# Vector engine's period for the attention scores: placement of the waits around the row-maximum reductions, and initialisation of the maxima buffer

A Trainium2 kernel in raw Bass, reviewed for correctness before it was run.

## The reference

~~~python
import numpy as np
import jax
import jax.numpy as jnp
def _softmax(x, axis=-1):
    return jax.nn.softmax(x, axis=axis)
def _gelu(x):
    return jax.nn.gelu(x, approximate=True)
def _silu(x):
    return jax.nn.silu(x)
def _sigmoid(x):
    return jax.nn.sigmoid(x)
def _layernorm(x, axis=-1, eps=1e-05):
    m = jnp.mean(x, axis=axis, keepdims=True)
    v = jnp.var(x, axis=axis, keepdims=True)
    return (x - m) / jnp.sqrt(v + eps)
def _scatter_add(tgt, idx, src, axis=0):
    return tgt.at[idx].add(src)
def _segment_sum(src, seg, n):
    return jax.ops.segment_sum(src, seg, n)
kernel_name = 'mk_seq_postln_d1_jaxref_r8_d5901f'
def setup_inputs(seed: int=0):
    np.random.seed(seed)
    _w = jnp.asarray
    def _L0_attn_setup():
        import jax, jax.numpy as jnp
        import numpy as np
        import math
        B, T, C = (2, 256, 256)
        NH, L = (16, 128)
        key = jax.random.key(seed)
        ks = jax.random.split(key, 7)
        s = 0.02
        return {'x': jax.random.normal(ks[0], (B, T, C), dtype=jnp.float32), 'W_lat': jax.random.normal(ks[1], (C, L), dtype=jnp.float32) * s, 'b_lat': jnp.zeros((L,), dtype=jnp.float32), 'W_d': jax.random.normal(ks[2], (C, NH * L), dtype=jnp.float32) * s, 'b_d': jnp.zeros((NH * L,), dtype=jnp.float32), 'W_proj': jax.random.normal(ks[3], (NH * L, C), dtype=jnp.float32) * s, 'b_proj': jnp.zeros((C,), dtype=jnp.float32)}
    _L0_attn_in = _L0_attn_setup()
    def _L0_ffn_setup():
        import jax, jax.numpy as jnp
        import numpy as np
        B, S, D, DFF = (4, 512, 256, 1024)
        CAPACITY_FACTOR = 0.5
        K = int(CAPACITY_FACTOR * S)
        key = jax.random.key(seed)
        ks = jax.random.split(key, 5)
        hidden_states = jax.random.normal(ks[0], (B, S, D), dtype=jnp.float32)
        router_weight = jax.random.normal(ks[1], (D,), dtype=jnp.float32) * 0.02
        router_bias = jnp.zeros((1,), dtype=jnp.float32)
        w1 = jax.random.normal(ks[2], (D, DFF), dtype=jnp.float32) * (1.0 / np.sqrt(D))
        b1 = jnp.zeros((DFF,), dtype=jnp.float32)
        w2 = jax.random.normal(ks[3], (DFF, D), dtype=jnp.float32) * (1.0 / np.sqrt(DFF))
        b2 = jnp.zeros((D,), dtype=jnp.float32)
        return {'hidden_states': hidden_states, 'router_weight': router_weight, 'router_bias': router_bias, 'w1': w1, 'b1': b1, 'w2': w2, 'b2': b2}
    _L0_ffn_in = _L0_ffn_setup()
    _d = {'L0_attn_x': _L0_attn_in['x'], 'L0_attn_W_lat': _L0_attn_in['W_lat'], 'L0_attn_b_lat': _L0_attn_in['b_lat'], 'L0_attn_W_d': _L0_attn_in['W_d'], 'L0_attn_b_d': _L0_attn_in['b_d'], 'L0_attn_W_proj': _L0_attn_in['W_proj'], 'L0_attn_b_proj': _L0_attn_in['b_proj'], 'L0_ffn_router_weight': _L0_ffn_in['router_weight'], 'L0_ffn_router_bias': _L0_ffn_in['router_bias'], 'L0_ffn_w1': _L0_ffn_in['w1'], 'L0_ffn_b1': _L0_ffn_in['b1'], 'L0_ffn_w2': _L0_ffn_in['w2'], 'L0_ffn_b2': _L0_ffn_in['b2']}
    _x0 = _d['L0_attn_x']
    _d['L0_attn_x'] = jax.random.normal(jax.random.fold_in(jax.random.key(seed), 1), (2, 512, 256), dtype=_x0.dtype)
    del _x0
    return _d
def reference(L0_attn_x, L0_attn_W_lat, L0_attn_b_lat, L0_attn_W_d, L0_attn_b_d, L0_attn_W_proj, L0_attn_b_proj, L0_ffn_router_weight, L0_ffn_router_bias, L0_ffn_w1, L0_ffn_b1, L0_ffn_w2, L0_ffn_b2):
    def _L0_attn_ref(x, W_lat, b_lat, W_d, b_d, W_proj, b_proj):
        import jax, jax.numpy as jnp
        import numpy as np
        import math
        B, T, C = (2, 256, 256)
        NH, L = (16, 128)
        Bx, Tx, Cx = x.shape
        k = x @ W_lat + b_lat
        q = (x @ W_d + b_d).reshape(Bx, Tx, NH, L)
        q = jnp.transpose(q, (0, 2, 1, 3))
        scale = 1.0 / math.sqrt(L)
        att = jnp.einsum('bhtl,bsl->bhts', q, k) * scale
        causal = jnp.tril(jnp.ones((Tx, Tx), dtype=bool))
        att = jnp.where(causal[None, None], att, -jnp.inf)
        att = jax.nn.softmax(att, axis=-1)
        y = jnp.einsum('bhts,bsl->bhtl', att, k)
        y = jnp.transpose(y, (0, 2, 1, 3)).reshape(Bx, Tx, NH * L)
        return y @ W_proj + b_proj
    def _L0_ffn_ref(hidden_states, router_weight, router_bias, w1, b1, w2, b2):
        import jax, jax.numpy as jnp
        import numpy as np
        B, S, D, DFF = (4, 512, 256, 1024)
        CAPACITY_FACTOR = 0.5
        K = int(CAPACITY_FACTOR * S)
        b, s, d = hidden_states.shape
        scores = jnp.einsum('bsd,d->bs', hidden_states, router_weight) + router_bias[0]
        top_scores, indices = jax.lax.top_k(scores, K)
        weights = jax.nn.sigmoid(top_scores)
        selected = jnp.take_along_axis(hidden_states, indices[:, :, None], axis=1)
        h = jax.nn.gelu(jnp.einsum('bkd,df->bkf', selected, w1) + b1)
        processed = jnp.einsum('bkf,fd->bkd', h, w2) + b2
        weighted = processed * weights[:, :, None]
        flat = hidden_states.reshape(b * s, d)
        flat_idx = (indices + jnp.arange(b)[:, None] * s).reshape(-1)
        out = flat.at[flat_idx].add(weighted.reshape(b * K, d))
        return out.reshape(b, s, d)
    x = L0_attn_x
    x = _layernorm(x + _L0_attn_ref(x, L0_attn_W_lat, L0_attn_b_lat, L0_attn_W_d, L0_attn_b_d, L0_attn_W_proj, L0_attn_b_proj), axis=-1)
    x = _layernorm(x + _L0_ffn_ref(x, L0_ffn_router_weight, L0_ffn_router_bias, L0_ffn_w1, L0_ffn_b1, L0_ffn_w2, L0_ffn_b2), axis=-1)
    return x
_drawn_inputs = setup_inputs
def setup_inputs(seed=0):
    import zlib
    import numpy as np
    out = dict(_drawn_inputs(seed))
    spreads = {'L0_attn_b_lat': (0.0, 0.1),
     'L0_attn_b_d': (0.0, 2.0),
     'L0_attn_b_proj': (0.0, 0.1),
     'L0_ffn_b1': (0.0, 0.596),
     'L0_ffn_b2': (0.0, 0.411)}
    factors = {'L0_attn_W_d': 6.639}
    for name, (base, spread) in spreads.items():
        noise = np.random.default_rng([zlib.crc32(name.encode()), seed]).standard_normal(out[name].shape)
        drawn = base * np.exp(spread * noise) if base else spread * noise
        out[name] = jnp.asarray(drawn.astype(out[name].dtype))
    for name, factor in factors.items():
        out[name] = (out[name] * factor).astype(out[name].dtype)
    return out
~~~

## The kernel before

This version passed the check below.

Parts that the change does not touch are left out, as marked.

~~~python
import math
from contextlib import ExitStack
import concourse.bass as bass
from concourse import mybir
F32 = mybir.dt.float32
F32R = mybir.dt.float32r
BF16 = mybir.dt.bfloat16
ACT = mybir.ActivationFunctionType
ALU = mybir.AluOpType
P = 128
BATCH, SEQ, DIM = 2, 512, 256
HEADS, LAT = 16, 128
FFN = 1024
KEEP = SEQ // 2
TILES = SEQ // P
CH = DIM // P
FCH = FFN // P
RCH = KEEP // P
UNITS = BATCH * HEADS
SCALE = 1.0 / math.sqrt(LAT)
EPS = 1e-5
MASKED = -1.0e38
P_OFF = [P * (j * (j + 1) // 2) for j in range(TILES)]
P_COLS = P * TILES * (TILES + 1) // 2
PT_OFF = {2: 0, 1: 2 * P, 0: 5 * P}
PT_COLS = 9 * P
def mk_layer_kernel(nc, x, W_lat, b_lat, W_d, b_d, W_proj, b_proj, router_w, router_b,
                    w1, b1, w2, b2, out):
    with ExitStack() as top:
        def sb(name, shape, dt=F32, stack=top):
            return stack.enter_context(nc.sbuf_tensor(name, shape, dt))
        def sem(name):
            return top.enter_context(nc.semaphore(name))
        x1 = sb("x1", [P, BATCH * TILES, DIM])
        W2_AT = CH * FFN
        WF_COLS = W2_AT + FCH * DIM
# ... lines 37 to 45 left out
        B_LAT, B_ONE, BIASES = HEADS, HEADS + 1, HEADS + 1 + FCH
# ... lines 47 to 53 left out
        minus_half = sb("minus_half", [P, TILES])
        negmax = sb("negmax", [P, 2, TILES])
        sums = sb("sums", [P, 2, TILES])
        rinv = sb("rinv", [P, 2, TILES])
# ... lines 58 to 78 left out
        bank = [top.enter_context(nc.psum_tensor(f"bank{i}", [P, 512], F32)) for i in range(6)]
        ps_s3, ps_s2, ps_s10, ps_t0, ps_t1, ps_y = bank
        ps_q = ps_s3
        ps_out = top.enter_context(nc.psum_tensor("ps_out", [P, TILES, DIM], F32))
# ... lines 83 to 102 left out
        mask_done = sem("mask_done")
        scores_ready, negmax_done, exp_done, rinv_done = (
            sem(n) for n in ("scores_ready", "negmax_done", "exp_done", "rinv_done"))
        norm_act, norm_dve = sem("norm_act"), sem("norm_dve")
        pt_ready, pt_last_done, pt_hi_done, pt_lo_done = (
# ... lines 108 to 169 left out
        class Period:
# ... lines 171 to 174 left out
            def batch(self, k):
                return (self.fixed + k) // HEADS
            def place(self, k):
                return (self.fixed + k) % 2
            def use(self, k):
# ... lines 180 to 182 left out
        LOOPS = [(3, 5)]
        LAST = UNITS + 2
# ... lines 185 to 194 left out
        WAKING, AWAKE = 6, 3
        CONSTS = 6
        AT_OUT = HEADS + 1
        (AT_STATS, AT_VARIANCE, AT_APPLY, AT_SCORE, AT_TURN, AT_COMPARE, AT_COMPARE_2, AT_RANK,
         AT_SELECT, AT_SELECT_T) = range(AT_OUT + 1, AT_OUT + 11)
        WF_PERIODS = range(13, 29)
        WF_PART = WF_COLS // len(WF_PERIODS)
# ... lines 202 to 218 left out
        def _(sp):
            wd = W_d.rearrange("(c p) n -> p c n", p=P)
            def load_wd(unit, place, head):
                wait(sp, wd_split, unit - 1)
                sp.dma_start(wd_raw[place][:], wd[:, :, bass.ds(head * LAT, LAT)]).then_inc(wd_in[place], 16)
            def load_wp(unit, place, head):
                wait(sp, wp_split, unit - 1)
                sp.dma_start(wp_raw[place][:], W_proj[bass.ds(head * LAT, LAT), :]).then_inc(wp_in[place], 16)
            def load_x(b):
                for j in range(0, TILES, 2):
# ... lines 229 to 242 left out
            def period(at):
                if at.live(3) and at.fixed >= -1:
                    load_wd(at.p + 3, at.place(3), at.head(3))
                if at.live(0) and at.fixed >= 1:
                    load_wp(at.p, at.place(0), at.head(0))
                if at.fixed == 1:
                    sp.dma_start(wf_raw[:, 0:W2_AT].rearrange("p (c f) -> p c f", c=CH),
# ... lines 250 to 253 left out
            STORES = [(0, 0, 2), (0, 2, 4), (1, 0, 2), (1, 2, 3), (1, 3, 4)]
# ... lines 255 to 261 left out
        def _(pe):
# ... lines 263 to 315 left out
            def scores(at, js):
                p, b, s = at.p, at.batch(0), at.place(0)
                if at.fixed == b * HEADS:
                    pe.wait_ge(kT_split, b + 1)
                    pe.wait_ge(kT_done, b + 1)
                for j in js:
# ... lines 322 to 333 left out
                    if j != 1:
                        last.then_inc(scores_ready, 1)
            def turn(at, n):
                p, s = at.p, at.place(-1)
                tiles, dst, _, _ = turns[n]
                if n == 0:
# ... lines 340 to 352 left out
            def queries(at):
                b, s = at.batch(1), at.place(1)
                wait(pe, wd_split, at.p + 2)
                wait(pe, negmax_done, at.p * 4 + 1)
# ... lines 357 to 360 left out
            def project(at):
                b, s = at.batch(-2), at.place(-2)
                head = at.fixed - 2 - b * HEADS
                wait(pe, wp_split, at.p - 1)
# ... lines 365 to 529 left out
            rank_cols(1, ps_t0)
            rank_rows(1, ps_t1)
            gather(1)
            scatter(0)
            hidden(1, range(FCH))
            for r in range(RCH):
                net_out(1, r)
            scatter(1)
        @block.scalar
        def _(act):
            def split_queries(k, place, head):
                wait(act, q_ready, k + 1)
                wait(act, scores_ready, k * 3 - 3)
                bias = bias_cols[:, bass.ds(head, 1)]
                act.activation(qT_first[place][:, :], ps_q[:, 0:P], ACT.Identity, bias=bias,
                               scale=1.0).then_inc(q_first_done, 1)
                act.activation(qT_hi[place][:, P:], ps_q[:, P:], ACT.Identity, bias=bias,
                               scale=1.0).then_inc(q_hi_done, 1)
            def x_high(b):
                for c in range(CH):
                    act.wait_ge(x_turned, CH * b + c + 1)
                    act.copy(xT_hi[b][:, c, :], (ps_t0, ps_t1)[c][:, :]).then_inc(x_hi_done, 1)
            def kT_high(b):
                act.wait_ge(*((kT_done, b + 1) if b else (kT_ready, 1)))
                act.activation(kT_hi[b][:, :], ps_kT, ACT.Identity, bias=bias_cols[:, B_LAT:B_LAT + 1],
                               scale=1.0).then_inc(kT_hi_done, 1)
            def k_high(b):
                act.wait_ge(k_turned, b + 1)
                act.copy(k_last[b][:, :], ps_k[:, SEQ - P:]).then_inc(k_last_done, 1)
                act.copy(k_hi[b][:, :, :], ps_k[:, 0:SEQ - P].rearrange("p (j l) -> p j l", l=LAT)).then_inc(k_hi_done, 1)
            x_high(0)
            act.wait_ge(bias_done, 1)
            kT_high(0)
            split_queries(0, 0, 0)
            x_high(1)
            k_high(0)
            def exps(at, js):
                s = at.place(0)
                for j in js:
                    wait(act, negmax_done, at.p * 4 + 4 - j)
                    act.activation(p_tile(s, j), p_tile(s, j), ACT.Exp, bias=negmax[:, s, j:j + 1],
                                   scale=-1.0, accum_out=sums[:, s, j:j + 1]).then_inc(exp_done, 1)
            def turned(at, n):
                wait(act, pt_ready, at.p * 3 - 2 + n)
                if n == 2:
                    act.copy(pT_last[:, :], ps_t0[:, 0:P]).then_inc(pt_last_done, 1)
                act.copy(pT_hi[:, turns[n][3]], turns[n][2]).then_inc(pt_hi_done, 1)
            def period(at):
                p = at.p
                if at.live(-2):
                    wait(act, y_ready, p - 1)
                    wait(act, proj_done, p - 2)
                    act.copy(yT_hi[:, :], ps_y[:, :]).then_inc(y_hi_done, 1)
                if at.fixed - 1 == AT_TURN:
                    row_of_scores(0, ps_t1)
                if at.fixed - 1 == AT_RANK:
                    col_of_ranks(0, ps_t1)
                if at.fixed - 1 == AT_SELECT:
                    row_of_ranks(0, ps_t1)
                if at.fixed == 1:
                    k_high(1)
                if at.live(0):
                    exps(at, (3,))
                if at.live(-1):
                    wait(act, y_ready, p - 1)
                    turned(at, 0)
                    turned(at, 1)
                if at.fixed == UNITS:
                    act.wait_ge(consts, CONSTS)
                    act.activation(gelu_first[:, :], zero[:, 0:1], ACT.Gelu_apprx_tanh)
                    chosen(0)
                if at.live(0):
                    exps(at, (2,))
                if at.live(1) and at.fixed >= 0:
                    split_queries(p + 1, at.place(1), at.head(1))
                if at.live(-1):
                    turned(at, 2)
                if at.live(0):
                    exps(at, (1, 0))
                    wait(act, rinv_done, p + 1)
                    act.mul(p_tile(at.place(0), 3), p_tile(at.place(0), 3),
                            rinv[:, at.place(0), 3:4]).then_inc(norm_act, 1)
                if at.fixed == 0:
                    kT_high(1)
                if at.fixed in (AT_COMPARE_2, AT_RANK):
                    x1_high(0, at.fixed - AT_COMPARE_2)
            def x1_high(b, half):
                t = slice(b * TILES + 2 * half, b * TILES + 2 * half + 2)
                act.wait_ge(ln_done[b], 2 * half + 2)
                act.copy(x1_hi[:, t, :], x1[:, t, :]).then_inc(x1_hi_done[b], 1)
            def row_of_scores(b, src):
                act.wait_ge(score_turned[b], 1)
                if b:
                    act.wait_ge(compared[0], 3 * TILES - 1)
                act.copy(score_row[:, :], src[:, :]).then_inc(score_row_done[b], 1)
                act.activation(half_tanh[:, b, :], score[:, b, :], ACT.Tanh, bias=0.0, scale=0.5).then_inc(tanh_done[b], 1)
            def row_of_ranks(b, src):
                act.wait_ge(rank_row_ready[b], 1)
                if b:
                    act.wait_ge(selT_done[0], RCH)
                act.copy(rank_row[:, :], src[:, :]).then_inc(rank_row_done[b], 1)
            def col_of_ranks(b, src):
                act.wait_ge(rank_ready[b], 1)
                if b:
                    act.wait_ge(sel_done[0], TILES)
                    act.wait_ge(rank_row_ready[0], 1)
                act.copy(rank[:, :], src[:, 0:TILES]).then_inc(rank_done[b], 1)
            def gelu(b, f):
                act.wait_ge(hid_ready[b], f + 1)
                if b:
                    act.wait_ge(hid_split[0], f + 1)
                act.activation(hid[:, f, :], hidden_bank(f), ACT.Gelu_apprx_tanh,
                               bias=bias_cols[:, B_ONE + f:B_ONE + f + 1], scale=1.0).then_inc(gelu_done[b], 1)
            def hidden_high(b, f):
                act.wait_ge(gelu_done[b], f + 1)
                act.copy(hid_hi[:, b, f, :], hid[:, f, :]).then_inc(hid_hi_done[b], 1)
            def hidden_layer(b):
                for f in range(FCH):
                    gelu(b, f)
                    if f and not (b == 0 and f == 2):
                        hidden_high(b, f - 1)
                    if b == 0 and f == 1:
                        hidden_high(b, f)
                hidden_high(b, FCH - 1)
            def chosen(b):
                for c in range(CH):
                    act.wait_ge(gathered[b], c + 1)
                    act.copy(xs_hi[:, b, c, :], chosen_bank(c)).then_inc(xs_hi_done[b], 1)
            def net_high(b, r):
                act.wait_ge(net_ready[b], r + 1)
                act.copy(net_hi[:, b, r, :], net_bank(b, r)).then_inc(net_hi_done[b], 1)
            periods(act, period)
            hidden_layer(0)
            row_of_scores(1, ps_t0)
            for half in range(2):
                x1_high(1, half)
            net_high(0, 0)
            col_of_ranks(1, ps_t0)
            row_of_ranks(1, ps_t1)
            net_high(0, 1)
            chosen(1)
            hidden_layer(1)
            for r in range(RCH):
                net_high(1, r)
            for j in range(TILES):
                act.wait_ge(minus_mean_done, j // 2 + 1)
                act.activation(squared[:, j, :], x1[:, TILES + j, :], ACT.Square, bias=minus_mean[:, j:j + 1],
                               scale=1.0, accum_out=squares[:, j:j + 1]).then_inc(squares_done, 1)
        @block.vector
        def _(dve):
            def queries_low(k, place, head):
                wait(dve, q_hi_done, k + 1)
                dve.scalar_tensor_tensor(qT_lo[place][:, P:], ps_q[:, P:], bias_cols[:, bass.ds(head, 1)],
                                         qT_hi[place][:, P:].bitcast(F32), ALU.add, ALU.subtract).then_inc(q_lo_done, 1)
            dve.memset(still[:, :], 0.0).then_inc(still_filled, 1)
            def x_low(b, c):
                dve.wait_ge(x_hi_done, CH * b + c + 1)
                dve.tensor_tensor(xT_lo[b][:, c, :], (ps_t0, ps_t1)[c][:, :],
                                  xT_hi[b][:, c, :].bitcast(F32), ALU.subtract).then_inc(x_split, 1)
            def kT_bias(b):
                dve.wait_ge(kT_ready, b + 1)
                dve.tensor_scalar(kT[b][:, :], ps_kT, bias_cols[:, B_LAT:B_LAT + 1], None,
                                  ALU.add).then_inc(kT_done, 1)
            def kT_low(b):
                dve.wait_ge(kT_hi_done, b + 1)
                dve.scalar_tensor_tensor(kT_lo[b][:, :], ps_kT, bias_cols[:, B_LAT:B_LAT + 1],
                                         kT_hi[b][:, :].bitcast(F32), ALU.add, ALU.subtract).then_inc(kT_split, 1)
            def k_low(b):
                dve.wait_ge(k_hi_done, b + 1)
                dve.tensor_tensor(k_lo[b][:, :, :], ps_k[:, 0:SEQ - P].rearrange("p (j l) -> p j l", l=LAT),
                                  k_hi[b][:, :, :].bitcast(F32), ALU.subtract).then_inc(k_split, 1)
            dve.wait_ge(wlat_in, 16)
            dve.tensor_copy(wlat_hi[:], wlat_raw[:]).then_inc(wlat_hi_done, 1)
            dve.wait_ge(wlat_hi_done, 1)
            dve.tensor_tensor(wlat_lo[:], wlat_raw[:], wlat_hi[:].bitcast(F32), ALU.subtract).then_inc(wlat_split, 1)
            for c in range(CH):
                x_low(0, c)
            dve.wait_ge(bias_turned, 1)
            dve.tensor_copy(bias_cols[:, :], ps_s2[:, 0:BIASES]).then_inc(bias_done, 1)
            dve.wait_ge(bias_done, 1)
            kT_low(0)
            kT_bias(0)
            queries_low(0, 0, 0)
            x_low(1, 0)
            dve.wait_ge(mask_done, 1)
            def maxima(at, js):
                s = at.place(0)
                for j in js:
                    dve.tensor_tensor_reduce(p_tile(s, j), score_bank[j], mask_row[:, (TILES - 1 - j) * P:],
                                             -SCALE, -MASKED, ALU.add, ALU.min,
                                             accum_out=negmax[:, s, j:j + 1]).then_inc(negmax_done, 1)
            def turned(at, n):
                wait(dve, pt_hi_done, at.p * 3 - 2 + n)
                _, _, src, dst = turns[n]
                dve.tensor_tensor(pT_lo[:, dst], src, pT_hi[:, dst].bitcast(F32), ALU.subtract).then_inc(pt_lo_done, 1)
            def period(at):
                p = at.p
                if at.live(0):
                    wait(dve, scores_ready, p * 3 + 1)
                if at.live(0):
                    maxima(at, (3,))
                if at.live(-2):
                    wait(dve, y_hi_done, p - 1)
                    dve.tensor_tensor(yT_lo[:, :], ps_y[:, :], yT_hi[:, :].bitcast(F32),
                                      ALU.subtract).then_inc(y_lo_done, 1)
                if at.live(0):
                    wait(dve, scores_ready, p * 3 + 2)
                    maxima(at, (2,))
                early_piece(at)
                if at.live(-1):
                    turned(at, 0)
                    turned(at, 1)
                if at.live(0):
                    wait(dve, scores_ready, p * 3 + 3)
                if at.fixed == UNITS:
                    chosen_low(0)
                if at.live(0):
                    maxima(at, (1, 0))
                if at.fixed == 0:
                    x_low(1, 1)
                    k_low(0)
                if at.live(1) and at.fixed >= 0:
                    queries_low(p + 1, at.place(1), at.head(1))
                if at.fixed == 0:
                    kT_bias(1)
                if at.live(-1):
                    turned(at, 2)
                s = at.place(0)
                if at.live(0):
                    wait(dve, exp_done, p * 4 + 4)
                    dve.reciprocal(rinv[:, s, :], sums[:, s, :]).then_inc(rinv_done, 1)
                late_piece(at)
                if at.live(0):
                    wait(dve, rinv_done, p + 1)
                    for j in (2, 1, 0):
                        dve.tensor_scalar(p_tile(s, j), p_tile(s, j), rinv[:, s, j:j + 1], None,
                                          ALU.mult).then_inc(norm_dve, 1)
            def early_piece(at):
                if at.fixed == 1:
                    k_low(1)
                if at.fixed == AT_STATS:
                    take_out(0, 1)
                if at.fixed == AT_VARIANCE:
                    layernorm_stats(0, 0, 1)
                if at.fixed == AT_APPLY:
                    layernorm_apply(0, 0, 0)
                if at.fixed == AT_SCORE:
                    router_dots(0, 0)
                if at.fixed == AT_TURN:
                    router_scores(0)
                if at.fixed == AT_COMPARE:
                    compare(0, (0,))
                if at.fixed == AT_COMPARE_2:
                    compare(0, (2,))
                if at.fixed == AT_SELECT:
                    select(0, range(0, 2))
                if at.fixed == AT_SELECT_T:
                    select_turned(0, 0)
            def late_piece(at):
                if at.fixed == 1:
                    kT_low(1)
                if at.fixed == AT_OUT:
                    take_out(0, 0)
                if at.fixed == AT_STATS:
                    layernorm_stats(0, 0, 0)
                if at.fixed == AT_VARIANCE:
                    for half in range(2):
                        variance(0, 0, half)
                if at.fixed == AT_APPLY:
                    layernorm_apply(0, 0, 1)
                if at.fixed == AT_SCORE:
                    router_dots(0, 1)
                if at.fixed == AT_COMPARE:
                    compare(0, (1,))
                if at.fixed == AT_COMPARE_2:
                    compare(0, (3,))
                if at.fixed == AT_SELECT:
                    select(0, range(2, TILES))
                if at.fixed == AT_SELECT_T:
                    select_turned(0, 1)
                    weights(0)
            def take_out(b, half):
                dve.wait_ge(*((proj_half, 1) if b and half == 0 else (proj_done, (b + 1) * HEADS)))
                dve.wait_ge(x1_started, b + 1)
                t = slice(b * TILES + 2 * half, b * TILES + 2 * half + 2)
                dve.tensor_tensor(x1[:, t, :], ps_out[:, 2 * half:2 * half + 2, :], x1[:, t, :],
                                  ALU.add).then_inc(out_taken, 1)
            def layernorm_stats(b, which, half):
                k = which * BATCH + b
                tiles = range(2 * half, 2 * half + 2)
                if which == 0:
                    dve.wait_ge(out_taken, 2 * b + half + 1)
                for j in tiles:
                    if which:
                        dve.wait_ge(sum_done[b], j + 1)
                    dve.bn_stats(st[:, k, j, :], x1[:, b * TILES + j, :]).then_inc(stats_done[b], 1)
            def variance(b, which, half):
                k = which * BATCH + b
                for j in range(2 * half, 2 * half + 2):
                    dve.wait_ge(stats_done[b], which * TILES + j + 1)
                    dve.bn_aggr(mv[:, k, j, :], st[:, k, j, :]).then_inc(aggr_done[b], 1)
                dve.wait_ge(aggr_done[b], which * TILES + 2 * half + 2)
                t = slice(2 * half, 2 * half + 2)
                dve.tensor_scalar(ve[:, k, t], mv[:, k, t, 1], EPS, None, ALU.add).then_inc(var_done[b], 1)
            def layernorm_apply(b, which, half):
                k = which * BATCH + b
                dve.wait_ge(rstd_done[b], 2 * which + half + 1)
                for j in range(2 * half, 2 * half + 2):
                    r = x1[:, b * TILES + j, :]
                    dve.tensor_scalar(r, r, mv[:, k, j, 0:1], rstd[:, k, j:j + 1],
                                      ALU.subtract, ALU.mult).then_inc(ln_done[b], 1)
            def router_dots(b, half):
                if b == 0:
                    dve.wait_ge(consts, CONSTS)
                for j in range(2 * half, 2 * half + 2):
                    dve.wait_ge(ln_done[b], j + 1)
                    dve.scalar_tensor_tensor(sel[:, b * TILES + j, :], x1[:, b * TILES + j, :], 1.0,
                                             rw_all[:, :], ALU.mult, ALU.mult,
                                             accum_out=dots[:, b, j:j + 1]).then_inc(dots_done[b], 1)
            def router_scores(b):
                dve.wait_ge(dots_done[b], TILES)
                dve.tensor_scalar(score[:, b, :], dots[:, b, :], rb_all[:, 0:1], None, ALU.add).then_inc(score_done[b], 1)
            def compare(b, tiles):
                dve.wait_ge(score_row_done[b], 1)
                if b:
                    dve.wait_ge(rank_ready[0], 1)
                for t in tiles:
                    mine, own = score[:, b, t:t + 1], (t + 1) * P
                    dve.tensor_scalar(beats[:, t, 0:own], score_row[:, 0:own], mine, None,
                                      ALU.is_lt).then_inc(compared[b], 1)
                    if own < SEQ:
                        dve.tensor_scalar(beats[:, t, own:], score_row[:, own:], mine, None,
                                          ALU.is_le).then_inc(compared[b], 1)
                    dve.scalar_tensor_tensor(ties[:, t, :], score_row[:, t * P:own], mine, earlier[:, :],
                                             ALU.is_equal, ALU.mult).then_inc(compared[b], 1)
            def select(b, tiles):
                dve.wait_ge(rank_done[b], 1)
                for j in tiles:
                    dve.tensor_scalar(sel[:, b * TILES + j, :], iota_row[:, :], rank[:, j:j + 1], None,
                                      ALU.is_equal).then_inc(sel_done[b], 1)
            def select_turned(b, q):
                dve.wait_ge(rank_row_done[b], 1)
                dve.tensor_scalar(selT[:, b, q, :], rank_row[:, :], iota_col[:, q:q + 1], None,
                                  ALU.is_equal).then_inc(selT_done[b], 1)
            def weights(b):
                dve.wait_ge(tanh_done[b], 1)
                dve.tensor_scalar(weight[:, b, :], half_tanh[:, b, :], 0.5, 0.5, ALU.mult, ALU.add).then_inc(weight_done[b], 1)
            def chosen_low(b):
                for c in range(CH):
                    dve.wait_ge(xs_hi_done[b], c + 1)
                    dve.tensor_tensor(xs_lo[:, b, c, :], chosen_bank(c),
                                      xs_hi[:, b, c, :].bitcast(F32), ALU.subtract).then_inc(xs_split[b], 1)
            def net_low(b, r):
                dve.wait_ge(net_hi_done[b], r + 1)
                dve.tensor_tensor(net_lo[:, b, r, :], net_bank(b, r), net_hi[:, b, r, :].bitcast(F32),
                                  ALU.subtract).then_inc(net_split[b], 1)
            def add_up(b, j):
                if j == 0:
                    dve.wait_ge(weight_done[b], 1)
                    dve.wait_ge(x1_doubled[b], 1)
                r = x1[:, b * TILES + j, :]
                dve.wait_ge(scattered[b], j + 1 if b else j // 2 + 1)
                dve.scalar_tensor_tensor(r, scatter_bank(b, j),
                                         weight[:, b, j:j + 1], r, ALU.mult, ALU.add,
                                         accum_out=z_sum[:, j:j + 1]).then_inc(sum_done[b], 1)
            periods(dve, period)
            for half in range(2):
                take_out(1, half)
                layernorm_stats(1, 0, half)
                variance(1, 0, half)
            for half in range(2):
                layernorm_apply(1, 0, half)
                router_dots(1, half)
            router_scores(1)
            compare(1, range(TILES))
            net_low(0, 0)
            select(1, range(TILES))
            net_low(0, 1)
            chosen_low(1)
            for q in range(RCH):
                select_turned(1, q)
            weights(1)
            for f in range(FCH):
                dve.wait_ge(hid_hi_done[1], f + 1)
                dve.tensor_tensor(hid_lo[:, 1, f, :], hid[:, f, :], hid_hi[:, 1, f, :].bitcast(F32),
                                  ALU.subtract).then_inc(hid_split[1], 1)
                if f < TILES:
                    add_up(0, f)
            for half in range(2):
                layernorm_stats(0, 1, half)
                variance(0, 1, half)
            net_low(1, 0)
            for half in range(2):
                layernorm_apply(0, 1, half)
            net_low(1, 1)
            for half in range(2):
                for j in range(2 * half, 2 * half + 2):
                    add_up(1, j)
                t = slice(2 * half, 2 * half + 2)
                dve.wait_ge(sum_done[1], 2 * half + 2)
                dve.tensor_scalar(minus_mean[:, t], z_sum[:, t], -1.0 / DIM, None,
                                  ALU.mult).then_inc(minus_mean_done, 1)
            for half in range(2):
                t = slice(2 * half, 2 * half + 2)
                dve.wait_ge(squares_done, 2 * half + 2)
                dve.tensor_scalar(ve[:, 2 * BATCH - 1, t], squares[:, t], 1.0 / DIM, EPS,
                                  ALU.mult, ALU.add).then_inc(var_done[1], 1)
            for half in range(2):
                dve.wait_ge(rstd_done[1], 2 + half + 1)
                for j in range(2 * half, 2 * half + 2):
                    z = x1[:, TILES + j, :]
                    dve.tensor_scalar(z, z, minus_mean[:, j:j + 1], rstd[:, 2 * BATCH - 1, j:j + 1],
                                      ALU.add, ALU.mult).then_inc(ln_done[1], 1)
        @block.gpsimd
        def _(pool):
            def split(hi, lo, src, hi_done, split_done, number):
# ... lines 946 to 950 left out
                pool.tensor_tensor(lo, src, hi.bitcast(F32), ALU.subtract).then_inc(split_done, 1)
            def split_wd(unit, place, use):
                wait(pool, wd_in[place], (use + 1) * 16)
                wait(pool, q_ready, unit - 1)
                split(wd_hi[place][:], wd_lo[place][:], wd_raw[place][:], wd_hi_done, wd_split, unit)
            pool.memset(ident[:, :], 0.0).then_inc(filled, 1)
            pool.memset(zero[:, :], 0.0).then_inc(filled, 1)
# ... lines 958 to 969 left out
            def period(at):
                if at.live(-1):
                    wait(pool, norm_dve, at.p * 3)
                if at.live(2):
                    split_wd(at.p + 2, at.place(2), at.use(2))
                if at.live(-1):
                    s = at.place(-1)
                    wait(pool, wp_in[s], (at.use(-1) + 1) * 16)
                    wait(pool, proj_done, at.p - 2)
# ... lines 979 to 1043 left out
_INS = ["L0_attn_x", "L0_attn_W_lat", "L0_attn_b_lat", "L0_attn_W_d", "L0_attn_b_d", "L0_attn_W_proj",
        "L0_attn_b_proj", "L0_ffn_router_weight", "L0_ffn_router_bias", "L0_ffn_w1", "L0_ffn_b1",
        "L0_ffn_w2", "L0_ffn_b2"]
def kernel(**inputs):
# ... lines 1048 to 1052 left out
    for name in _INS:
        a = np.ascontiguousarray(inputs[name])
        arrays[f"in_{name}"] = a
        args.append(nc.dram_tensor(f"in_{name}", a.shape, mybir.dt.from_np(a.dtype), kind="ExternalInput").ap())
    out = nc.dram_tensor("out", (BATCH, SEQ, DIM), F32, kind="ExternalOutput").ap()
# ... lines 1058 to 1061 left out
~~~

## The change

Each attention period takes four row maxima on the Vector engine, straight from the score banks in PSUM. The change clears the period's `negmax` columns before the first reduction. It also moves the second and third waits on `scores_ready` one Vector instruction earlier, so that each reduction follows another Vector instruction instead of starting directly behind its wait. The arithmetic and the semaphore totals are meant to stay the same.

~~~diff
--- before.py
+++ after.py
@@ -726,22 +726,24 @@
                 p = at.p
                 if at.live(0):
                     wait(dve, scores_ready, p * 3 + 1)
                 if at.live(0):
+                    dve.memset(negmax[:, at.place(0), :], 0.0)
                     maxima(at, (3,))
+                    wait(dve, scores_ready, p * 3 + 2)
                 if at.live(-2):
                     wait(dve, y_hi_done, p - 1)
                     dve.tensor_tensor(yT_lo[:, :], ps_y[:, :], yT_hi[:, :].bitcast(F32),
                                       ALU.subtract).then_inc(y_lo_done, 1)
                 if at.live(0):
-                    wait(dve, scores_ready, p * 3 + 2)
                     maxima(at, (2,))
                 early_piece(at)
                 if at.live(-1):
                     turned(at, 0)
+                if at.live(0):
+                    wait(dve, scores_ready, p * 3 + 3)
+                if at.live(-1):
                     turned(at, 1)
-                if at.live(0):
-                    wait(dve, scores_ready, p * 3 + 3)
                 if at.fixed == UNITS:
                     chosen_low(0)
                 if at.live(0):
                     maxima(at, (1, 0))
~~~

## The check

The check is the build for the chip, then a run in the instruction-level simulator with its race detector on. The run must end, and the outputs must be finite and agree with the reference within bounds. The ways it can end:

A. it passes
B. a data race: two accesses to the same memory (SBUF, PSUM or DRAM) that nothing orders, a PSUM bank conflict among them
C. a semaphore race: a wait that different increments can meet, or an increment or clear that is not ordered with a wait and can change what the wait sees
D. deadlock or hang: instructions wait on each other for ever, whether the build finds the cycle, the simulator stops, or the run times out
E. NaN or inf turns up in an output or on the way
F. wrong values: finite, but they differ from the reference by more than the check allows
G. a read of memory that was never written or still holds another tile's data, or an access out of bounds
H. the build refuses the kernel: no space, an operand or instruction that the hardware rules do not allow, or a check of the builder such as low-precision accumulation
I. the chip stops the program with an error

## The review, before the run

**1. The new write to `negmax` (least trusted).**
`dve.memset(negmax[:, at.place(0), :], 0.0)` writes all four columns of one place and carries no `then_inc`. The next Vector instruction is `maxima(at, (3,))`. Its `accum_out=negmax[:, s, j:j+1]` writes column 3 of the same place, and no wait stands between the two.

The reductions for columns 2, 1 and 0 overwrite the rest later. In period 0 the waits before them are on `scores_ready`, which the Tensor engine raises, and they say nothing about the memset having landed.

The rest of the kernel does not rely on Vector program order for shared bytes:
- `wlat_hi` is followed by `dve.wait_ge(wlat_hi_done, 1)`.
- `bias_cols` is followed by a wait on `bias_done`.
- `rinv` is followed by `wait(dve, rinv_done, p + 1)`.
- The scratch written to `sel` by `router_dots` is separated from `select` by the `dots_done` wait.
- The reuse of `z_sum` is separated by `sum_done`.

The Trainium skill's VectorE page says the drain between Vector instructions is not a data-visibility fence, and measures stale same-engine reads after writes. Its measurement covers read-after-write, not write-after-write. A detector that orders by semaphores would still see two unordered writes to `negmax[:, s, 3]` in period 0.

The Scalar engine's read `bias=negmax[:, s, j:j+1]` waits on `negmax_done`, which only the reductions raise. That orders the memset before the read only if in-order completion is credited. The only other visible Vector or Scalar instruction without an increment is the `gelu_first` table warm-up.

**2. Memset against the previous user of the place.**
Place s was last used in period p-2. There, Exp read `negmax` and raised `exp_done`, and the Vector engine waited for `(p-2)*4+4` before the reciprocal. The Exp itself had waited for that period's reductions. The old reads and writes are ordered before the new memset, so this is safe.

**3. Moved waits: counts.**
`scores_ready` rises three times a period: after j=3, after j=2, and once for the pair 1, 0. The thresholds `p*3+1`, `+2` and `+3` are unchanged and still precede the reductions they guard. The `live(0)` and `live(-1)` guards are kept, so tail periods do not gain a wait.

**4. Moved waits: deadlock.**
`y_lo_done` is now raised only after the j=2 scores, where before it needed only j=3. If the Tensor engine ran `project` before the j=2 scores, the two engines would wait on each other from period 2 onward.

Likewise `turned(at, 1)` now follows the last scores. A Tensor wait on that `pt_lo_done` before scores 1 and 0 would close a cycle.

The Tensor engine's period body is not shown. The old Vector order (reduction 2, turns 0 and 1, then reductions 1 and 0) suggests that scores 2 come early and turn 2 late, which is compatible. `queries` needs only `negmax_done >= p*4+1`, which reduction 3 raises before either moved wait. This stays a residual risk. It could bite no earlier than period 1, after the period 0 memset.

**5. Numerics.**
If the writes land in program order, every memset zero is replaced before Exp reads it. The reduction is seeded by `-MASKED`, not by the old contents, and the previous version worked without initialising `negmax`. Values should not change.

**6. Build and space.**
An fp32 SBUF memset of `[P, 4]` is legal, and no new buffer or semaphore appears. `p_tile`, the PSUM banks and `yT_lo` keep their guards, and some only become stricter.

The most likely first failure is the race detector reporting the memset against the reduction's accumulator write. A pass requires same-engine writes to count as ordered and the hidden Tensor order to fit the moved waits.

Chances: A 0.23, B 0.58, C 0.01, D 0.14, E 0.01, F 0.01, G 0.01, H 0.01, I 0.00.

Forecast: B.

## The result

The version failed with a data race.

~~~text
RaceCondition: Single-core race (core 0)
WRITE(negmax) without proper synchronization with prior op WRITE(negmax) which is DVE instruction #11, but this WRITE is only synchronized with DVE instructions through #9.
Prior Instruction I-3172 : DVE Memset wait:S[scores_ready]>=1 out=[dt.float32@negmax_set:[[8, 128], [1, 4]]] mode=Const constant=0 
Current Instruction I-3173 : DVE TENSOR_TENSOR_REDUCE_ADD_MIN out=[dt.float32@probs0_set+768:[[1280, 128], [1, 512]], dt.float32@negmax_set+3:[[8, 128], [1, 1]]] in=[dt.float32@bank0_set:[[512, 128], [1, 512]], dt.float32@mask_row_set:[[512, 128], [1, 512]], 100000000000000000000000000000000000000, -0.08838834764831843] isa_opcode=174 verify=True op_name=TENSOR_TENSOR_REDUCE_ADD_MIN rd1_en=True subdim=0 shape=CustomDveShape.TTSS imm2=0.0 row=1 perf_max=0 stateful=False 
~~~

## The repair

A later version passed the same check. Against the failing version:

~~~diff
--- before.py
+++ after.py
@@ -47,18 +47,19 @@
         bias_rows = sb("bias_rows", [BIASES, P])
         bias_cols = sb("bias_cols", [P, BIASES])
         bproj_all = sb("bproj_all", [P, DIM])
         b2_all = sb("b2_all", [P, DIM])
         rw_all = sb("rw_all", [P, DIM])
         rb_all = sb("rb_all", [P, 1])
         zero = sb("zero", [P, 512])
         minus_half = sb("minus_half", [P, TILES])
         negmax = sb("negmax", [P, 2, TILES])
+        begun = sb("begun", [P, 1])
         sums = sb("sums", [P, 2, TILES])
         rinv = sb("rinv", [P, 2, TILES])
         st = sb("st", [P, BATCH * 2, TILES, 6])
         mv = sb("mv", [P, BATCH * 2, TILES, 2])
         ve = sb("ve", [P, BATCH * 2, TILES])
         rstd = sb("rstd", [P, BATCH * 2, TILES])
         z_sum, minus_mean, squares = (sb(n, [P, TILES]) for n in ("z_sum", "minus_mean", "squares"))
         squared = sb("squared", [P, TILES, DIM])
         dots = sb("dots", [P, BATCH, TILES])
@@ -721,19 +722,19 @@
             def turned(at, n):
                 wait(dve, pt_hi_done, at.p * 3 - 2 + n)
                 _, _, src, dst = turns[n]
                 dve.tensor_tensor(pT_lo[:, dst], src, pT_hi[:, dst].bitcast(F32), ALU.subtract).then_inc(pt_lo_done, 1)
             def period(at):
                 p = at.p
                 if at.live(0):
                     wait(dve, scores_ready, p * 3 + 1)
                 if at.live(0):
-                    dve.memset(negmax[:, at.place(0), :], 0.0)
+                    dve.memset(begun[:, :], 0.0)
                     maxima(at, (3,))
                     wait(dve, scores_ready, p * 3 + 2)
                 if at.live(-2):
                     wait(dve, y_hi_done, p - 1)
                     dve.tensor_tensor(yT_lo[:, :], ps_y[:, :], yT_hi[:, :].bitcast(F32),
                                       ALU.subtract).then_inc(y_lo_done, 1)
                 if at.live(0):
                     maxima(at, (2,))
                 early_piece(at)
~~~

## Which parts matter

Each of these was run through the same check:

- only the part of the repair at lines 56 to 56 (from `sums = sb("sums", [P, 2, TILES])`) of the failing version: failed with a data race, as before

## Why

**The fault.** Two consecutive Vector instructions write the same bytes, and no semaphore stands between them:

- `dve.memset(negmax[:, at.place(0), :], 0.0)` writes all four columns of one place and has no `then_inc`.
- `maxima(at, (3,))` follows at once. Its reduction writes `accum_out=negmax[:, s, j:j+1]`, which is column 3 of that place.

The message names this pair. The Memset's output `negmax_set:[[8, 128], [1, 4]]` is elements 0 to 3, that is, place 0. The reduction's second output is `negmax_set+3`. Its first output, `probs0_set+768`, matches `P_OFF[3]` = 128 * 6 = 768, so j is 3. The wait `scores_ready>=1` equals `p * 3 + 1` only for p = 0, so this is period 0.

**The numbers 11 and 9.** Counting the Vector block from 1 and leaving out waits:

- the memset of `still` is 1;
- the two `wlat` instructions are 2 and 3;
- `x_low(0, c)` gives 4 and 5;
- the copy to `bias_cols` is 6;
- `kT_low(0)` is 7 and `kT_bias(0)` is 8;
- `queries_low(0, 0, 0)` is 9;
- `x_low(1, 0)` is 10;
- the new memset is 11.

So the reduction is known to follow Vector work only through `queries_low`. That fits a chain `q_lo_done`, Tensor engine scores, `scores_ready`. The Tensor engine's wait in that chain is in lines left out, so this link is inferred.

The `scores_ready` wait is attached to the Memset in the message, and the reduction is printed with none. That wait also could not help, because the increment that meets it is raised without reference to the memset. Program order on the engine is not counted as order.

**The repair.** It allocates `begun` as `[P, 1]` and points the memset at it. The memset and the reduction then share no bytes. The allocation alone was run and failed with a data race as before, so the changed target of the memset decides. The allocation is needed only to give it a place to write.

This removes the conflict and does not merely hide it, because in the lines shown only the reductions still write `negmax`. The zeros were never needed: every column is written by a reduction before Exp reads it. The version before the change passed without them.

The memset of `begun` has no increment either, and it is repeated in every period that takes maxima. It passes because, on the evidence of the word "through", the detector credits a whole prefix of the engine's instructions. `wait(dve, rinv_done, p + 1)` waits on a later Vector instruction of the same period, so the next period's memset counts as ordered. This explanation is inferred from the wording and the pass.

The moved waits on `scores_ready` stay in the repaired version, which passes. They have nothing to do with the race, and they cause no deadlock.

**Not settled.** Only the first race is reported, so it is open whether the reductions for columns 2, 1 and 0 would also have been flagged. Not run: deleting the memset and keeping the moved waits, or keeping it on `negmax` with an increment and a wait before the reduction.

## On a chip

Harm is possible in principle but not shown. The Trainium skill's page on VectorE perf modes says the drain between Vector instructions is no data-visibility fence, but it measures stale reads after writes, not two writes that land in the wrong order. By the code, a zero that survived in `negmax` would be a bias common to the row in both Exp and its sum, so it would cancel in the softmax unless Exp overflowed or underflowed.

## The review in hindsight

The review was right, and in the first place it looked. The deciding step was that the memset "carries no `then_inc`", that the reduction writes column 3 of the same place, and that "no wait stands between the two". It also saw that waits on `scores_ready` come from the Tensor engine and say nothing about the memset. It supported this with other places where the kernel waits on its own Vector increments, such as `wlat_hi_done` and `rinv_done`. It placed the failure in period 0, where the message puts it.

It left 0.14 for a deadlock from the moved waits, since the Tensor engine's period body is left out. The repaired version keeps those waits and passes, which closes the doubt. It rightly argued that such a deadlock could not come before the race. No real flaw in the reasoning appears.

## What to carry to other kernels

When an instruction is inserted ahead of another on the same engine, list the bytes both write, accumulator outputs included. If they overlap, look between them for a wait on the increment of the first one or of a later compute instruction of the same engine, or for an explicit drain, because program order alone did not count here, and a wait on another engine's semaphore shows of this engine's work only what that engine had itself waited for. An initialising write to a buffer that is fully overwritten before any read contributes nothing to the result and adds a second writer. If an instruction is wanted only for its position, give it a destination that no other instruction reads or writes, and check how its own repeats are ordered.
